# A change to a kernel

A Trainium2 kernel in raw Bass. Each change is traced through the code before it is run; then its result is given, and at the end why.

## The inputs

The reference program's inputs, by name, type and shape:

~~~text
x: float32 [32, 64, 512]
ctx_4096: float32 [32, 64, 512]
fside_Bx32xSxS2_0: float32 [32, 32, 64, 64]
mask_BxSxS2_bk0: bool [32, 64, 64]
g_xattn: float32 [1]
g_ffn: float32 [1]
L0_xattn_Wq: float32 [512, 4096]
L0_xattn_Wk: float32 [512, 4096]
L0_xattn_Wv: float32 [512, 4096]
L0_xattn_Wo: float32 [4096, 512]
L0_ffn_c1_w: float32 [16, 512]
L0_ffn_c2_w: float32 [1792, 16]
L0_ffn_w1: float32 [1792, 512]
L0_ffn_w2t: float32 [1792, 512]
~~~

## The kernel

This version passes the check below. Parts that the changes do not touch are left out, as marked.

~~~python
from contextlib import ExitStack
import numpy as np
import concourse.bass as bass
from concourse import mybir
F32 = mybir.dt.float32
F32R = mybir.dt.float32r
BF16 = mybir.dt.bfloat16
U8 = mybir.dt.uint8
ALU = mybir.AluOpType
ACT = mybir.ActivationFunctionType
AX = mybir.AxisListType
B, S, D, H, DH = 32, 64, 512, 32, 128
INTER, SPARSITY, RANK = 1792, 32, 16
P = 128
PAIRS = B * S // P
HALVES = 2
PPH = PAIRS // HALVES
HTOK = PPH * P
HPG = 2
GROUPS = H // HPG
GC = HPG * DH
ITERS = HALVES * GROUPS
CH = D // P
TB = 512
NTB = HTOK // TB
OUTS = 12
HUS = 2 * OUTS // PPH
PIECE = 1024
RAW = 3
XR = 3
SCALE = float(np.float32(1.0) / np.sqrt(np.float32(DH)))
EPS = 1e-5
MASKED = -1e37
IC = INTER // P
NBLK = INTER // SPARSITY
IB = [(0, 512), (512, 512), (1024, 512), (1536, 256)]
TGRP = [(0, 4), (4, 4), (8, 4), (12, 2)]
X2R = 5
FU = 256
SLOTS = ITERS * PPH
FIRST_SLOT = -PPH
POOL_CONSTS = 4 + SPARSITY
def pieces():
    start = [("wk", 0, PIECE)] + [("ctx", c, PIECE) for c in range(CH)] + [("wv", 0, PIECE)]
    out = [(*q, FIRST_SLOT - 1, "act", "dve") for q in start]
    for s in range(FIRST_SLOT, SLOTS):
        it, i = divmod(s, PPH)
        for at, kind, nxt in ((1, "wq", 1), (4, "wo", 1), (3, "wk", 2), (6, "wv", 2)):
            if i == at and it + nxt < ITERS:
                out.append((kind, it + nxt, PIECE, s, "dve", "pool"))
        if s in (xn_base(1) - 2, xn_base(1) - 1):
            c = CH + 2 * (s - xn_base(1) + 2)
            out += [("ctx", c, PIECE, s, "dve", "dve"), ("ctx", c + 1, PIECE, s, "dve", "dve")]
        if it == ITERS - 1 and i == 0:
            out += [("c1", 0, CH * P, s, "dve", "pool"), ("c2", 0, PIECE, s, "dve", "dve"),
                    ("c2", 1, INTER - PIECE, s, "dve", "dve")]
        if it == ITERS - 1 and 1 <= i < 5:
            out += [("w1", n, PIECE, s, "dve", "dve" if n % 2 else "pool")
                    for n in range(2 * i - 2, min(2 * i, 7))]
    out += [("w2", n, PIECE, SLOTS + 3, "dve", "pool") for n in range(7)]
    return out
def ffn_uses():
    turn = [0, 0]
    def two(base, i, use):
        turn[i] += 1
        return (use, base + (turn[i] - 1) % 2)
    out = [two(0, 0, ("x", 0)), two(0, 0, ("x", 1)), two(0, 0, ("t", 0))]
    out += [two(0, 0, ("sel", 0, k)) for k in range(4)]
    out += [two(0, 0, ("h", 0, k)) for k in range(4)]
    for j in range(PAIRS):
        for k in range(4):
            if j == 0:
                out.append((("sel", 1, k), 2 + k % 2))
            if j and k == 0:
                out.append((("out", j - 1), 6))
            out.append(two(4, 1, ("ht", j, k)))
            if j % 2 == 0 and j + 3 < PAIRS and k == 1:
                out += [two(4, 1, ("x", j + 2)), two(4, 1, ("x", j + 3))]
        if j % 2 == 0 and j + 3 < PAIRS:
            out.append((("t", j // 2 + 1), 7))
        for k in range(4):
            if j + 1 < PAIRS:
                out.append((("h", j + 1, k), k % 2))
            if j + 2 < PAIRS:
                out.append((("sel", j + 2, k), 2 + k % 2))
    out.append((("out", PAIRS - 1), 6))
    return out
def xn_base(half):
    return PPH * (GROUPS * half - 1)
def x_tiles():
    out = []
    for s in range(FIRST_SLOT - 1, SLOTS + 3):
        for half in range(HALVES):
            j = s - xn_base(half)
            if 0 <= j < 4:
                out += [("ln", PPH * half + 2 * j, s), ("ln", PPH * half + 2 * j + 1, s)]
            p = s - 3 - PPH * (GROUPS * (half + 1) - 1)
            if 0 <= p < PPH:
                out.append(("res", PPH * half + p, s))
    return out
def psw_uses():
    out = []
    for s in range(FIRST_SLOT, SLOTS + 2):
        if 0 <= s - 2 < SLOTS:
            out.append(("wo", s - 2))
        for half in range(HALVES):
            j = s - xn_base(half)
            if 0 <= j < 4:
                out += [("xn", PPH * half + 2 * j), ("xn", PPH * half + 2 * j + 1)]
    return out
def build(nc, x, ctx_t, bias, mask, gates, wq, wk, wv, wo, c1, c2, w1, w2, out):
    PIECES = pieces()
    piece_no = {(q[0], q[1]): n for n, q in enumerate(PIECES)}
    F_USES = ffn_uses()
# ... lines 115 to 120 left out
    XT = x_tiles()
    xt_no = {(k, t): n for n, (k, t, _) in enumerate(XT)}
    PSW = psw_uses()
    psw_no = {u: n for n, u in enumerate(PSW)}
    n_psw = len(PSW)
    LN_TILES = PAIRS
    x1_dram = nc.dram_tensor("x1_between_halves", [PAIRS, P, D], F32, kind="Internal").ap()
    with ExitStack() as whole:
        def sb(stack, name, shape, dt):
            return stack.enter_context(nc.sbuf_tensor(name, shape, dt))
        def sem(name):
            return whole.enter_context(nc.semaphore(name))
        bank = [whole.enter_context(nc.psum_tensor(f"bank{i}", [P, 512], F32)) for i in range(8)]
        ident = sb(whole, "ident", [P, P], F32)
        raw = [sb(whole, f"raw{i}", [P, PIECE], F32) for i in range(RAW)]
# ... lines 136 to 144 left out
        with ExitStack() as st:
            xnt = [sb(st, f"xnt_{n}", [P, CH, HTOK], F32R) for n in ("hi", "lo")]
            ctxt = [sb(st, f"ctxt_{n}", [P, CH, HTOK], F32R) for n in ("hi", "lo")]
            wkvq = {k: [sb(st, f"{k}_{n}", [P, CH, GC], F32R) for n in ("hi", "lo")]
                    for k in ("wk", "wv", "wq")}
            kt, v, bias_in = [None] * 2, [None] * 2, [None] * 2
            for i in range(2):
                kt[i] = sb(st, f"kt{i}", [P, HPG, HTOK], F32)
                v[i] = sb(st, f"v{i}", [P, PPH, GC], F32)
                bias_in[i] = sb(st, f"bias_in{i}", [P, PPH, HPG * S], F32)
            qt = sb(st, "qt", [P, HPG, HTOK], F32)
            acc = sb(st, "attn_sum", [P, PPH, D], F32)
            wo_s = [[sb(st, f"wo{i}_{n}", [P, HPG, D], F32R) for n in ("hi", "lo")] for i in range(2)]
            cxo = [[sb(st, f"attn_t{i}_{n}", [P, HPG, P], F32R) for n in ("hi", "lo")] for i in range(2)]
            mask_in = sb(st, "mask_in", [P, PAIRS, S], U8)
            mask_add = sb(st, "mask_add", [P, PAIRS, S], BF16)
            valid = sb(st, "row_has_key", [P, PAIRS], F32)
            bm = [sb(st, f"bias_mask{i}", [P, HPG, S], F32) for i in range(2)]
            sc = [sb(st, f"scores{i}", [P, HPG, S], F32) for i in range(2)]
            ex = [sb(st, f"exp{i}", [P, HPG, S], F32) for i in range(2)]
            negmax = [sb(st, f"negmax{i}", [P, HPG], F32) for i in range(2)]
            rsum = [sb(st, f"rowsum{i}", [P, HPG], F32) for i in range(2)]
            rinv = [sb(st, f"rowinv{i}", [P, HPG], F32) for i in range(2)]
            pb = [sb(st, f"probs_blockdiag{i}", [P, HPG, P], F32) for i in range(2)]
            pt = [sb(st, f"probs_t{i}", [P, HPG, P], F32) for i in range(2)]
            xt = [sb(st, f"x_tile{i}", [P, D], F32) for i in range(XR)]
        with ExitStack() as st:
            w1s = [sb(st, f"w1_{n}", [P, CH * INTER], F32R) for n in ("hi", "lo")]
            c1s = [sb(st, f"c1_{n}", [P, CH, P], F32R) for n in ("hi", "lo")]
            c2s = sb(st, "c2_stacked", [P, INTER], F32R)
            xft, ts, x2 = [None] * 2, [None] * 2, [None] * X2R
            def per_unit(i):
                xft[i] = [sb(st, f"xft{i}_{n}", [P, CH, FU], F32R) for n in ("hi", "lo")]
                ts[i] = sb(st, f"low_rank_stacked{i}", [P, FU], F32R)
                x2[2 * i:2 * i + 2] = [sb(st, f"x1_tile{n}", [P, D], F32) for n in (2 * i, 2 * i + 1)]
# ... lines 180 to 190 left out
        raw_in = [sem(f"dma_raw{i}") for i in range(RAW)]
# ... lines 192 to 196 left out
        x1_out = [sem(f"dma_x1_store{i}") for i in range(PPH)]
        out_sem = [sem(f"dma_out{i}") for i in range(X2R)]
        pe_proj = sem("pe_proj")
        pe_score = sem("pe_score")
# ... lines 201 to 211 left out
        act_hi = sem("act_hi")
# ... lines 213 to 244 left out
        block = whole.enter_context(nc.Block())
        def wait(eng, s, n):
            if n > 0:
                eng.wait_ge(s, n)
        def ring(eng, sems, n):
            eng.wait_ge(sems[n % len(sems)], 16 * (n // len(sems) + 1))
        def dest(kind, i):
            if kind == "ctx":
                return ctxt[0][:, i % CH, :], ctxt[1][:, i % CH, :]
            if kind in wkvq:
                return [t[:, :, :].rearrange("p a b -> p (a b)") for t in wkvq[kind]]
            if kind == "wo":
                return [t[:, :, :].rearrange("p a b -> p (a b)") for t in wo_s[i % 2]]
            if kind == "w1":
                return [t[:, i * PIECE:(i + 1) * PIECE] for t in w1s]
            if kind == "w2":
                return w2s[:, i, 0, :], w2s[:, i, 1, :]
            if kind == "c1":
                return [t[:, :, :].rearrange("p a b -> p (a b)") for t in c1s]
            a = i * PIECE
            b = min(a + PIECE, INTER)
            return c2s[:, a:b], c2s[:, a:b]
        def source(kind, i):
            if kind == "ctx":
                return ctx_t[i // CH, i % CH]
            if kind in ("wk", "wv", "wq", "wo"):
                return {"wk": wk, "wv": wv, "wq": wq, "wo": wo}[kind][i % GROUPS]
            if kind == "c1":
                return c1
            t = {"w1": w1, "w2": w2, "c2": c2}[kind]
            return t[:, i * PIECE:min((i + 1) * PIECE, t.shape[1])]
        def wait_dest_free(eng, kind, i):
            if kind == "ctx" and i >= CH:
                wait(eng, pe_proj, OUTS * (GROUPS - 1) + 8)
            if kind in wkvq:
                wait(eng, pe_proj, OUTS * (i - 1) + {"wk": 4, "wv": 8, "wq": 12}[kind])
            if kind == "wo" and i >= 2:
                wait(eng, pe_psw, psw_no[("wo", PPH * (i - 1) - 1)] + 1)
            if kind == "c1":
                wait_early_free(eng)
            if kind == "w2" and i == 0:
                wait_late_free(eng)
        hi_sem = {"dve": dve_hi, "act": act_hi}
        lo_sem = {"dve": dve_lo, "pool": pool_lo}
        def pieces_to(n, column):
            return sum(q[column] == PIECES[n][column] for q in PIECES[:n + 1])
        def wait_hi(eng, n):
            wait(eng, hi_sem[PIECES[n][4]], pieces_to(n, 4))
        def wait_split(eng, n):
            wait(eng, lo_sem[PIECES[n][5]], pieces_to(n, 5))
        def wait_bank_free(eng, use):
            b = f_before[use]
            if b is None:
                bk = f_bank[use]
                wait(eng, (act_proj, act_proj, dve_s, dve_s, act_pt, dve_clo, dve_psw, dve_psw)[bk],
                     (OUTS * ITERS, OUTS * ITERS, SLOTS, SLOTS, SLOTS, SLOTS, n_psw, n_psw)[bk])
            elif b[0] in ("x", "t", "out"):
                wait(eng, {"x": dve_fx, "t": dve_t, "out": dve_o}[b[0]], b[1] + 1)
            else:
                wait(eng, {"sel": act_i, "h": dve_hm, "ht": dve_hl}[b[0]], 4 * b[1] + b[2] + 1)
        def wait_early_free(eng):
            wait(eng, pe_proj, OUTS * ITERS)
            wait(eng, pe_score, PPH * (ITERS - 1))
            wait(eng, pe_pv, PPH * (ITERS - 1))
            wait(eng, pool_bm, PPH * (ITERS - 1))
        def wait_late_free(eng):
            wait(eng, pe_psw, n_psw)
            wait(eng, dve_acc, PAIRS)
            for q in x1_out:
                eng.wait_ge(q, 16 * HALVES)
        @block.sync
        def _(sp):
            todo = []
            def add(slot, order, f):
                todo.append((slot, order, len(todo), f))
            def load_piece(n):
                kind, i, cols = PIECES[n][:3]
                if n >= RAW:
                    wait_split(sp, n - RAW)
                sp.dma_start(raw[n % RAW][:, 0:cols], source(kind, i)).then_inc(raw_in[n % RAW], 16)
            def load_x(n):
                kind, t, _ = XT[n]
                if n >= XR:
                    k0, t0, _ = XT[n - XR]
                    if k0 == "ln":
                        wait(sp, dve_xn, t0 + 1)
                    else:
                        wait(sp, dve_acc, t0 + 1)
                sp.dma_start(xt[n % XR][:, :], x[t]).then_inc(xt_in[n % XR], 16)
            def load_bias(it):
                wait(sp, pool_bm, PPH * (it - 1))
                sp.dma_start(bias_in[it % 2][:, :, :], bias[it]).then_inc(bias_sem[it % 2], 16)
            def store_x1(t):
                wait(sp, dve_acc, t + 1)
                sp.dma_start(x1_dram[t], acc[:, t % PPH, :]).then_inc(x1_out[t % PPH], 16)
            def load_x2(t):
                if t >= X2R:
                    sp.wait_ge(out_sem[t % X2R], 16 * (t // X2R))
                elif t < 2:
                    wait_early_free(sp)
                elif t == 2:
                    wait_late_free(sp)
                sp.wait_ge(x1_out[t % PPH], 16 * (t // PPH + 1))
                sp.dma_start(x2[t % X2R][:, :], x1_dram[t]).then_inc(x2_in[t % X2R], 16)
            for t in range(2):
                add(PPH * (ITERS - 1), -1, lambda t=t: load_x2(t))
            for t in range(2, X2R):
                add(SLOTS + 3, -1, lambda t=t: load_x2(t))
            add(-97, 0, lambda: sp.dma_start(mask_in[:, :, :], mask).then_inc(mask_sem, 16))
            for n in range(len(PIECES)):
                add(PIECES[n - RAW][3] if n >= RAW else -99, 0, lambda n=n: load_piece(n))
            for n in range(len(XT)):
                add(XT[n - XR][2] if n >= XR else -98, 1, lambda n=n: load_x(n))
            for it in range(ITERS):
# ... lines 359 to 363 left out
            for item in todo[:2 * RAW]:
                item[3]()
            sp.dma_start(gate_in[:, :], gates).then_inc(gate_sem, 16)
            for item in todo[2 * RAW:]:
                item[3]()
            for t in range(PAIRS):
                wait(sp, dve_o, t + 1)
                sp.dma_start(out[t], x2[t % X2R][:, :]).then_inc(out_sem[t % X2R], 16)
                if t + X2R < PAIRS:
                    load_x2(t + X2R)
            for k in range(X2R):
                sp.wait_ge(out_sem[k], 16 * len(range(k, PAIRS, X2R)))
            for k in range(PPH):
                sp.wait_ge(x1_out[k], 16 * HALVES)
        @block.gpsimd
        def _(pool):
            pool.memset(ident[:, :], 0.0).then_inc(pool_own, 1)
            for i in range(2):
                pool.memset(pb[i][:, :, :], 0.0).then_inc(pool_c, 1)
            pool.memset(minus_half[:, :], -0.5).then_inc(pool_c, 1)
            for t in range(SPARSITY):
                pool.memset(rank_w[:, t:t + 1], float(SPARSITY - t)).then_inc(pool_c, 1)
            wait(pool, pool_own, 1)
            pool.affine_select(out=ident[:, :], in_=ident[:, :], compare_op=ALU.not_equal, fill=1.0,
                               base=0, pattern=[[-1, P]], channel_multiplier=1).then_inc(pool_c, 1)
            own = [1]
            def do_rstd(n):
                wait(pool, dve_stat, n + 1)
                wait(pool, dve_xn, n - 1)
                pool.tensor_scalar(veps[n % 2][:, :], mv[n % 2][:, 1:2], EPS, None, ALU.add)\
                    .then_inc(pool_own, 1)
                own[0] += 1
                wait(pool, pool_own, own[0])
                pool.tensor_tensor(rstd[n % 2][:, :], veps[n % 2][:, :], minus_half[:, :], ALU.pow)\
                    .then_inc(pool_rstd, 1)
            def do_bm(s):
                it, p = divmod(s, PPH)
                if s == 0:
                    wait(pool, dve_mask, 2)
                if p == 0:
                    ring(pool, bias_sem, it)
                wait(pool, dve_s, s - 1)
                tile = PPH * (it // GROUPS) + p
                pool.tensor_tensor(
                    bm[s % 2][:, :, :], bias_in[it % 2][:, p, :].rearrange("p (h k) -> p h k", h=HPG),
                    mask_add[:, tile, :].unsqueeze(1).broadcast_to([P, HPG, S]), ALU.add)\
                    .then_inc(pool_bm, 1)
            def do_lo(n):
                kind, i, cols = PIECES[n][:3]
                hi, lo = dest(kind, i)
                wait_hi(pool, n)
                pool.tensor_tensor(lo, raw[n % RAW][:, 0:cols], hi.bitcast(F32), ALU.subtract)\
                    .then_inc(pool_lo, 1)
            def rank(t):
                wait(pool, dve_e, t + 1)
                pool.tensor_tensor(is_max[:, :, :], is_max[:, :, :],
                                   rank_w[:, :].unsqueeze(1).broadcast_to([P, NBLK, SPARSITY]), ALU.mult)\
                    .then_inc(pool_e, 1)
            n = 0
            for s in range(FIRST_SLOT - 1, SLOTS + 4):
# ... lines 424 to 427 left out
                    do_rstd(LN_TILES)
                    do_rstd(LN_TILES + 1)
                if 0 <= s + 1 < SLOTS:
                    do_bm(s + 1)
                if s == SLOTS - 3:
                    rank(0)
                if s == SLOTS + 3:
                    do_rstd(LN_TILES + 2)
                    do_rstd(LN_TILES + 3)
                while n < len(PIECES) and PIECES[n][3] == s:
                    if PIECES[n][5] == "pool":
                        do_lo(n)
                    n += 1
                    if s == SLOTS + 3 and n == len(PIECES) - 4:
                        rank(1)
            for j in range(PAIRS):
                if j % 2 and j + 4 < PAIRS:
                    do_rstd(LN_TILES + j + 3)
                    do_rstd(LN_TILES + j + 4)
                if j + 2 < PAIRS:
                    rank(j + 2)
        @block.scalar
        def _(act):
            for n, (kind, i, cols, _, by, _) in enumerate(PIECES):
                if by == "act":
                    ring(act, raw_in, n)
                    act.activation(dest(kind, i)[0], raw[n % RAW][:, 0:cols], ACT.Copy).then_inc(act_hi, 1)
            act.wait_ge(gate_sem, 16)
            act.activation(gate[:, :], gate_in[:, :], ACT.Tanh).then_inc(act_gate, 1)
            def evac(n):
                it, k = divmod(n, OUTS)
                wait(act, pe_proj, n + 1)
                b = bank[n % 2][:, :]
                if k < 4:
                    tb, h = divmod(k, HPG)
                    wait(act, pe_score, PPH * (it - 1))
                    o = kt[it % 2][:, h, tb * TB:(tb + 1) * TB]
                elif k < 8:
                    j = k - 4
                    wait(act, pe_pv, PPH * (it - 1))
                    o = v[it % 2][:, 2 * j:2 * j + 2, :].rearrange("p a b -> p (a b)")
                else:
                    tb, h = divmod(k - 8, HPG)
                    wait(act, pe_score, PPH * (it - 1) + (tb + 1) * (TB // P))
                    o = qt[:, h, tb * TB:(tb + 1) * TB]
                act.activation(o, b, ACT.Copy).then_inc(act_proj, 1)
            def exps(s):
                wait(act, dve_max, s + 1)
                wait(act, dve_p, s - 1)
                for h in range(HPG):
                    last = act.activation(ex[s % 2][:, h, :], sc[s % 2][:, h, :], ACT.Exp,
                                          bias=negmax[s % 2][:, h:h + 1], scale=1.0,
                                          accum_out=rsum[s % 2][:, h:h + 1])
                last.then_inc(act_exp, 1)
            def probs_t(s):
                wait(act, pe_pt, s + 1)
                wait(act, pe_pv, s - 1)
                act.activation(pt[s % 2][:, :, :].rearrange("p a b -> p (a b)"), bank[4][:, 0:HPG * P],
                               ACT.Copy).then_inc(act_pt, 1)
            def chi(s):
                wait(act, pe_pv, s + 1)
                if s >= 2:
                    wait(act, pe_psw, psw_no[("wo", s - 2)] + 1)
                act.activation(cxo[s % 2][0][:, :, :].rearrange("p a b -> p (a b)"),
                               bank[5][:, 0:HPG * P], ACT.Copy).then_inc(act_chi, 1)
            def xhi(t):
                n = psw_no[("xn", t)]
                wait(act, pe_psw, n + 1)
                if t >= PPH:
                    wait(act, pe_proj, OUTS * GROUPS)
                p = t % PPH
                act.activation(xnt[0][:, :, p * P:(p + 1) * P],
                               bank[6 + n % 2][:, :].rearrange("p (c t) -> p c t", c=CH),
                               ACT.Copy).then_inc(act_xhi, 1)
            def fx_hi(t):
                wait(act, pe_x, t + 1)
                wait(act, pe_h, 4 * (2 * (t // 2) - 2))
                u, a = divmod(t, 2)
                act.activation(xft[u % 2][0][:, :, a * P:(a + 1) * P],
                               bank[f_bank[("x", t)]][:, :].rearrange("p (c t) -> p c t", c=CH),
                               ACT.Copy).then_inc(act_fx, 1)
            def sel(t, k):
                wait(act, dve_e, t)
                a, w = IB[k]
                wait(act, pe_i, 4 * t + k + 1)
                act.activation(pick[:, a:a + w], bank[f_bank[("sel", t, k)]][:, 0:w], ACT.Copy)\
                    .then_inc(act_i, 1)
            def ht_hi(t, k):
                a, w = TGRP[k]
                wait(act, pe_ht, 4 * t + k + 1)
                if t:
                    wait(act, pe_ou, 4 * (t - 1) + k + 1)
                act.activation(hmt[0][:, a:a + w, :].rearrange("p a b -> p (a b)"),
                               bank[f_bank[("ht", t, k)]][:, 0:w * P], ACT.Copy).then_inc(act_h, 1)
            for s in range(FIRST_SLOT, SLOTS + 2):
                it, i = divmod(s, PPH)
# ... lines 524 to 548 left out
                    chi(s - 1)
                if done[2] is not None:
                    evac(done[2])
                if s == SLOTS - PPH + 3:
                    sel(0, 2)
                    sel(0, 3)
            wait_late_free(act)
            for j in range(PAIRS):
                for k in range(4):
                    if j == 0:
                        sel(1, k)
                    ht_hi(j, k)
                    if j % 2 == 0 and j + 3 < PAIRS and k == 1:
                        fx_hi(j + 2)
                        fx_hi(j + 3)
                for k in range(4):
                    if j + 2 < PAIRS:
                        sel(j + 2, k)
        @block.vector
        def _(dve):
            step = [0]
            def link(ins):
                step[0] += 1
                ins.then_inc(dve_step, 1)
                return step[0]
            def after(n):
                dve.wait_ge(dve_step, n)
            def masks():
                dve.wait_ge(mask_sem, 16)
                dve.tensor_scalar(mask_add[:, :, :], mask_in[:, :, :], -MASKED, MASKED, ALU.mult, ALU.add)\
                    .then_inc(dve_mask, 1)
                dve.tensor_reduce(valid[:, :], mask_in[:, :, :], AX.X, ALU.max).then_inc(dve_mask, 1)
            def split(n):
                kind, i, cols, _, by_hi, by_lo = PIECES[n]
                hi, lo = dest(kind, i)
                r = raw[n % RAW][:, 0:cols]
                if by_hi == "dve":
                    wait_dest_free(dve, kind, i)
                    ring(dve, raw_in, n)
                    dve.tensor_copy(hi, r).then_inc(dve_hi, 1)
                if by_lo == "dve":
                    wait_hi(dve, n)
                    if kind != "c2":
                        dve.tensor_tensor(lo, r, hi.bitcast(F32), ALU.subtract).then_inc(dve_lo, 1)
                        return
                    for q in (32, 96):
                        rows = slice(q, q + 32)
                        last = dve.tensor_tensor(lo[rows], r[rows], hi[rows].bitcast(F32), ALU.subtract)
                    last.then_inc(dve_lo, 1)
            def ln_stats(n, src):
                wait(dve, dve_xn, n - 1)
                wait(dve, pool_rstd, n - 1)
                a = link(dve.bn_stats(stats[n % 2][:, :], src))
                after(a)
                dve.bn_aggr(mv[n % 2][:, :], stats[n % 2][:, :]).then_inc(dve_stat, 1)
            def ln_norm(n, src, transposed, k):
                wait(dve, pool_rstd, n + 1)
                wait(dve, transposed, k)
                dve.tensor_scalar(xn[n % 2][:, :], src, mv[n % 2][:, 0:1], rstd[n % 2][:, :],
                                  ALU.subtract, ALU.mult).then_inc(dve_xn, 1)
            def scores(s):
                wait(dve, pe_score, s + 1)
                wait(dve, pool_bm, s + 1)
                wait(dve, act_exp, s - 1)
                dve.scalar_tensor_tensor(out=sc[s % 2][:, :, :],
                                         in0=bank[2 + s % 2][:, 0:HPG * S].rearrange("p (h k) -> p h k", h=HPG),
                                         scalar=SCALE, in1=bm[s % 2][:, :, :],
                                         op0=ALU.mult, op1=ALU.add).then_inc(dve_s, 1)
                wait(dve, dve_s, s + 1)
                dve.tensor_reduce(negmax[s % 2][:, :], sc[s % 2][:, :, :], AX.X, ALU.max, negate=True)\
                    .then_inc(dve_max, 1)
# ... lines 620 to 633 left out
            def clo(s):
                wait(dve, act_chi, s + 1)
                hi, lo = (t[:, :, :].rearrange("p a b -> p (a b)") for t in cxo[s % 2])
                dve.tensor_tensor(lo, bank[5][:, 0:HPG * P], hi.bitcast(F32), ALU.subtract)\
                    .then_inc(dve_clo, 1)
# ... lines 639 to 657 left out
            def xlo(t):
                n = psw_no[("xn", t)]
                p = t % PPH
                wait(dve, act_xhi, t + 1)
                dve.tensor_tensor(xnt[1][:, :, p * P:(p + 1) * P],
                                  bank[6 + n % 2][:, :].rearrange("p (c t) -> p c t", c=CH),
                                  xnt[0][:, :, p * P:(p + 1) * P].bitcast(F32), ALU.subtract)\
                    .then_inc(dve_psw, 1)
            L = LN_TILES
            def f_ln(ts_):
                for t in ts_:
                    ring(dve, x2_in, t)
                    ln_stats(L + t, x2[t % X2R][:, :])
                for t in ts_:
                    if t >= 2:
                        ln_norm(L + t, x2[t % X2R][:, :], pe_x, t - 1)
                    else:
                        ln_norm(L + t, x2[t % X2R][:, :], pe_psw, psw_no[("xn", PAIRS - 2 + t)] + 1)
            def fx_lo(t):
                u, a = divmod(t, 2)
                wait(dve, act_fx, t + 1)
                dve.tensor_tensor(xft[u % 2][1][:, :, a * P:(a + 1) * P],
                                  bank[f_bank[("x", t)]][:, :].rearrange("p (c t) -> p c t", c=CH),
                                  xft[u % 2][0][:, :, a * P:(a + 1) * P].bitcast(F32), ALU.subtract)\
                    .then_inc(dve_fx, 1)
            def low_rank(u):
                wait(dve, pe_t, u + 1)
                wait(dve, pe_i, 4 * 2 * (u - 1))
                b = bank[f_bank[("t", u)]]
                a = link(dve.tensor_copy(ts[u % 2][:, :], b[:, 0:FU]))
                after(a)
                dve.tensor_tensor(ts[u % 2][64:128, :], b[64:128, 0:FU],
                                  ts[u % 2][64:128, :].bitcast(F32), ALU.subtract).then_inc(dve_t, 1)
            blk = pick[:, :].rearrange("p (n k) -> p n k", k=SPARSITY)
            mx_done = [0]
            def block_max(t, k):
                a, w = IB[k]
                wait(dve, act_i, 4 * t + k + 1)
                mx_done[0] = link(dve.tensor_reduce(
                    m1[:, a // SPARSITY:(a + w) // SPARSITY],
                    blk[:, a // SPARSITY:(a + w) // SPARSITY, :], AX.X, ALU.max))
            def mark_max(t):
                after(mx_done[0])
                wait(dve, dve_oh, t)
                dve.tensor_tensor(is_max[:, :, :], blk, m1[:, :].unsqueeze(2).broadcast_to([P, NBLK, SPARSITY]),
                                  ALU.is_equal).then_inc(dve_e, 1)
            def block_rank(t):
                wait(dve, pool_e, t + 1)
                mx_done[0] = link(dve.tensor_reduce(m2[:, :], is_max[:, :, :], AX.X, ALU.max))
            def first_max(t):
                after(mx_done[0])
                wait(dve, dve_hm, 4 * (t - 1))
                dve.tensor_tensor(first[t % 2][:, :, :], is_max[:, :, :],
                                  m2[:, :].unsqueeze(2).broadcast_to([P, NBLK, SPARSITY]),
                                  ALU.is_equal).then_inc(dve_oh, 1)
            def pick_h(t, k):
                a, w = IB[k]
                wait(dve, pe_h, 4 * t + k + 1)
                wait(dve, dve_oh, t + 1)
                wait(dve, pe_ht, 4 * (t - 1) + 4)
                dve.scalar_tensor_tensor(
                    out=hm[:, a:a + w], in0=bank[f_bank[("h", t, k)]][:, 0:w], scalar=0.0,
                    in1=first[t % 2][:, :, :].rearrange("p a b -> p (a b)")[:, a:a + w],
                    op0=ALU.max, op1=ALU.mult).then_inc(dve_hm, 1)
            def ht_lo(t, k):
                a, w = TGRP[k]
                wait(dve, act_h, 4 * t + k + 1)
                hi, lo = (x[:, a:a + w, :].rearrange("p a b -> p (a b)") for x in hmt)
                dve.tensor_tensor(lo, bank[f_bank[("ht", t, k)]][:, 0:w * P], hi.bitcast(F32), ALU.subtract)\
                    .then_inc(dve_hl, 1)
            def finish(t):
                wait(dve, pe_ou, 4 * t + 4)
                dve.scalar_tensor_tensor(out=x2[t % X2R][:, :], in0=bank[6][:, :], scalar=gate[:, 1:2],
                                         in1=x2[t % X2R][:, :], op0=ALU.mult, op1=ALU.add)\
                    .then_inc(dve_o, 1)
            n = 0
            for s in range(FIRST_SLOT - 1, SLOTS + 4):
# ... lines 735 to 770 left out
                if s == FIRST_SLOT + 4:
                    masks()
                if 0 <= s - 1 < SLOTS:
                    clo(s - 1)
                if early == 0:
                    f_ln((0, 1))
                if early == 4:
                    for k in range(4):
                        block_max(0, k)
                    mark_max(0)
                if early == 5:
                    block_rank(0)
                    first_max(0)
            f_ln((2, 3))
            for j in range(PAIRS):
                nxt = j + 1 < PAIRS
                prep = j % 2 == 0 and j + 3 < PAIRS
                if j == 0:
                    for k in range(4):
                        block_max(1, k)
                        ht_lo(0, k)
                        if k == 1:
                            fx_lo(2)
                            fx_lo(3)
                        if k == 3:
                            mark_max(1)
                    low_rank(1)
                    while n < len(PIECES):
                        split(n)
                        n += 1
                    block_rank(1)
                    first_max(1)
                else:
                    ht_lo(j, 0)
                    if nxt:
                        block_rank(j + 1)
                    ht_lo(j, 1)
                    if nxt:
                        first_max(j + 1)
                    if prep:
                        fx_lo(j + 2)
                        fx_lo(j + 3)
                    ht_lo(j, 2)
                    if prep:
                        low_rank(j // 2 + 1)
                    ht_lo(j, 3)
                    finish(j - 1)
                for k in range(4):
                    if nxt:
                        pick_h(j + 1, k)
                    if j + 2 < PAIRS:
                        block_max(j + 2, k)
                    if k == 2 and j % 2 and j + 4 < PAIRS:
                        f_ln((j + 3, j + 4))
                if j + 2 < PAIRS:
                    mark_max(j + 2)
            finish(PAIRS - 1)
        @block.tensor
        def _(pe):
            def three(o, a, b, first_mm, last_mm):
                pe.matmul(o, a[0], b[0], start=first_mm, stop=False)
                pe.matmul(o, a[0], b[1], start=False, stop=False)
                return pe.matmul(o, a[1], b[0], start=False, stop=last_mm)
            def hi_lo(ts_, *idx):
                return [t[idx] for t in ts_]
# ... lines 836 to 864 left out
            def scores(s):
                it, p = divmod(s, PPH)
                if p == 0:
                    wait(pe, act_proj, OUTS * (it + 1))
                wait(pe, dve_s, s - 1)
                for q in range(2):
                    cols = slice(p * P + q * S, p * P + (q + 1) * S)
                    for h in range(HPG):
                        mm = pe.matmul(bank[2 + s % 2][q * S:(q + 1) * S, h * S:(h + 1) * S],
                                       qt[:, h, cols], kt[it % 2][:, h, cols], start=True, stop=True)
                mm.then_inc(pe_score, 1)
            def probs_t(s):
                wait(pe, dve_p, s + 1)
                wait(pe, act_pt, s)
                for h in range(HPG):
                    mm = pe.transpose(bank[4][:, h * P:(h + 1) * P], pb[s % 2][:, h, :], ident[:, :])
                mm.then_inc(pe_pt, 1)
            def attend(s):
                it, p = divmod(s, PPH)
                wait(pe, act_pt, s + 1)
                wait(pe, dve_clo, s)
                for h in range(HPG):
                    mm = pe.matmul(bank[5][:, h * P:(h + 1) * P], v[it % 2][:, p, h * DH:(h + 1) * DH],
                                   pt[s % 2][:, h, :], start=True, stop=True)
                mm.then_inc(pe_pv, 1)
            def project_out(s):
                it = s // PPH
                n = psw_no[("wo", s)]
                wait(pe, dve_psw, n - 1)
                if s % PPH == 0:
                    wait_split(pe, piece_no[("wo", it)])
                wait(pe, dve_clo, s + 1)
                for h in range(HPG):
                    mm = three(bank[6 + n % 2][:, :], hi_lo(cxo[s % 2], full, h, full),
                               hi_lo(wo_s[it % 2], full, h, full), h == 0, h == HPG - 1)
                mm.then_inc(pe_psw, 1)
            def transpose_x(t):
                n = psw_no[("xn", t)]
                wait(pe, dve_psw, n - 1)
                wait(pe, dve_xn, t + 1)
                for c in range(CH):
                    mm = pe.transpose(bank[6 + n % 2][:, c * P:(c + 1) * P], xn[t % 2][:, c * P:(c + 1) * P],
                                      ident[:, :])
                mm.then_inc(pe_psw, 1)
            def f_transpose_x(t):
                wait_bank_free(pe, ("x", t))
                wait(pe, dve_xn, LN_TILES + t + 1)
                for c in range(CH):
                    mm = pe.transpose(bank[f_bank[("x", t)]][:, c * P:(c + 1) * P],
                                      xn[t % 2][:, c * P:(c + 1) * P], ident[:, :])
                mm.then_inc(pe_x, 1)
            def low_rank(u):
                wait_bank_free(pe, ("t", u))
                wait(pe, dve_fx, 2 * u + 2)
                if u == 0:
                    wait_split(pe, piece_no[("c1", 0)])
                for c in range(CH):
                    mm = three(bank[f_bank[("t", u)]][:, 0:FU], hi_lo(c1s, full, c, full),
                               hi_lo(xft[u % 2], full, c, full), c == 0, c == CH - 1)
                mm.then_inc(pe_t, 1)
            def selector(t, k):
                u, a = divmod(t, 2)
                wait_bank_free(pe, ("sel", t, k))
                wait(pe, dve_t, u + 1)
                if t == 0 and k == 0:
                    wait_split(pe, piece_no[("c2", 1)])
                c0, w = IB[k]
                pe.matmul(bank[f_bank[("sel", t, k)]][:, 0:w], ts[u % 2][:, a * P:(a + 1) * P],
                          c2s[:, c0:c0 + w], start=True, stop=True).then_inc(pe_i, 1)
            def hidden(t, k, cs):
                u, a = divmod(t, 2)
                c0, w = IB[k]
                if cs[0] == 0:
                    wait_bank_free(pe, ("h", t, k))
                    wait(pe, dve_fx, t + 1)
                    if t == 0:
                        for n in range(c0 * CH // PIECE, (c0 + w) * CH // PIECE):
                            wait_split(pe, piece_no[("w1", n)])
                for c in cs:
                    col = c0 * CH + c * w
# ... lines 945 to 949 left out
            def transpose_h(t, k):
                a, w = TGRP[k]
                wait_bank_free(pe, ("ht", t, k))
                wait(pe, dve_hm, 4 * t + k + 1)
                for c in range(a, a + w):
                    mm = pe.transpose(bank[f_bank[("ht", t, k)]][:, (c - a) * P:(c - a + 1) * P],
                                      hm[:, c * P:(c + 1) * P], ident[:, :])
                mm.then_inc(pe_ht, 1)
            def output(t, k):
                a, w = TGRP[k]
                if k == 0:
                    wait_bank_free(pe, ("out", t))
                wait(pe, dve_hl, 4 * t + k + 1)
                if t == 0:
                    for n in range(a // 2, (a + w + 1) // 2):
                        wait_split(pe, piece_no[("w2", n)])
                for c in range(a, a + w):
                    o = (c % 2) * D
                    wh, wl = (w2s[:, c // 2, q, o:o + D] for q in range(2))
                    mm = three(bank[6][:, :], hi_lo(hmt, full, c, full), (wh, wl), c == 0, c == IC - 1)
                mm.then_inc(pe_ou, 1)
            def filler(i, u):
                if i == 1 and u:
                    f_transpose_x(u - 1)
                if i == 2 and u == 1:
                    low_rank(0)
                if i == 3 and u:
                    selector(0, 2 * u - 2)
                    selector(0, 2 * u - 1)
                if i >= 4:
                    hidden(0, i - 4, ((0,), (1, 2), (3,))[u])
# ... lines 981 to 1001 left out
                    j = s - xn_base(half)
                    if 0 <= j < 4:
                        transpose_x(PPH * half + 2 * j)
                        transpose_x(PPH * half + 2 * j + 1)
            for j in range(PAIRS):
                prep = j % 2 == 0 and j + 3 < PAIRS
                for k in range(4):
                    if j == 0:
                        selector(1, k)
                    if j:
                        output(j - 1, k)
                    transpose_h(j, k)
                    if prep and k == 1:
                        f_transpose_x(j + 2)
                        f_transpose_x(j + 3)
                if prep:
                    low_rank(j // 2 + 1)
                for k in range(4):
                    if j + 1 < PAIRS:
# ... lines 1021 to 1025 left out
_ORDER = ["x", "ctx_t", "bias", "mask", "gates", "wq", "wk", "wv", "wo", "c1", "c2", "w1", "w2"]
def layouts(a):
    def cols(w):
        return w.reshape(CH, P, GROUPS, GC).transpose(2, 1, 0, 3).reshape(GROUPS, P, CH * GC)
    gates = np.concatenate([np.broadcast_to(a["g_xattn"].reshape(1, 1), (P, 1)),
# ... lines 1031 to 1034 left out
    c1 = np.zeros((D, 4, 32), np.float32)
    c1[:, :, :RANK] = a["L0_ffn_c1_w"].T[:, None, :]
    c2 = np.zeros((4, 32, INTER), np.float32)
    c2[:, :RANK, :] = a["L0_ffn_c2_w"].T[None]
    w1 = a["L0_ffn_w1"].T.reshape(CH, P, INTER).transpose(1, 0, 2)
# ... lines 1040 to 1054 left out
def kernel(**inputs):
# ... lines 1056 to 1060 left out
    for name in _ORDER:
        a = np.ascontiguousarray(laid[name])
        arrays[f"in_{name}"] = a
        args.append(nc.dram_tensor(f"in_{name}", a.shape, mybir.dt.from_np(a.dtype), kind="ExternalInput").ap())
    out = nc.dram_tensor("out_0", [PAIRS, P, D], F32, kind="ExternalOutput").ap()
# ... lines 1066 to 1069 left out
~~~

## The check

Each version is built for the chip and then run in the instruction-level simulator with its race detector on. The run must end, and the outputs must be finite and agree with the reference within bounds. A version can fail by a data race, a semaphore race, a deadlock, NaN or inf, wrong values, a read of memory that it has not written, or a refusal by the build. The simulator fills memory that was never written with NaN and refuses most reads of bytes that still belong to an earlier tile.

## Change 1, to the kernel above

~~~diff
--- before.py
+++ after.py
@@ -52,12 +52,12 @@
             c = CH + 2 * (s - xn_base(1) + 2)
             out += [("ctx", c, PIECE, s, "dve", "dve"), ("ctx", c + 1, PIECE, s, "dve", "dve")]
         if it == ITERS - 1 and i == 0:
-            out += [("c1", 0, CH * P, s, "dve", "pool"), ("c2", 0, PIECE, s, "dve", "dve"),
-                    ("c2", 1, INTER - PIECE, s, "dve", "dve")]
+            out += [("c1", 0, CH * P, s, "act", "pool"), ("c2", 0, PIECE, s, "act", "dve"),
+                    ("c2", 1, INTER - PIECE, s, "act", "dve")]
         if it == ITERS - 1 and 1 <= i < 5:
-            out += [("w1", n, PIECE, s, "dve", "dve" if n % 2 else "pool")
+            out += [("w1", n, PIECE, s, "act", "dve" if n % 2 else "pool")
                     for n in range(2 * i - 2, min(2 * i, 7))]
-    out += [("w2", n, PIECE, SLOTS + 3, "dve", "pool") for n in range(7)]
+    out += [("w2", n, PIECE, SLOTS + 3, "act", "pool" if n % 2 else "dve") for n in range(7)]
     return out
 def ffn_uses():
     turn = [0, 0]
@@ -68,13 +68,15 @@
     out += [two(0, 0, ("sel", 0, k)) for k in range(4)]
     out += [two(0, 0, ("h", 0, k)) for k in range(4)]
     for j in range(PAIRS):
+        if j == 0:
+            out += [two(4, 1, ("x", 2)), two(4, 1, ("x", 3))]
         for k in range(4):
             if j == 0:
                 out.append((("sel", 1, k), 2 + k % 2))
             if j and k == 0:
                 out.append((("out", j - 1), 6))
             out.append(two(4, 1, ("ht", j, k)))
-            if j % 2 == 0 and j + 3 < PAIRS and k == 1:
+            if j and j % 2 == 0 and j + 3 < PAIRS and k == 1:
                 out += [two(4, 1, ("x", j + 2)), two(4, 1, ("x", j + 3))]
         if j % 2 == 0 and j + 3 < PAIRS:
             out.append((("t", j // 2 + 1), 7))
@@ -148,12 +150,16 @@
             wkvq = {k: [sb(st, f"{k}_{n}", [P, CH, GC], F32R) for n in ("hi", "lo")]
                     for k in ("wk", "wv", "wq")}
             kt, v, bias_in = [None] * 2, [None] * 2, [None] * 2
-            for i in range(2):
+            def per_iteration(i):
                 kt[i] = sb(st, f"kt{i}", [P, HPG, HTOK], F32)
+                if i:
+                    qt[0] = sb(st, "qt", [P, HPG, HTOK], F32)
                 v[i] = sb(st, f"v{i}", [P, PPH, GC], F32)
                 bias_in[i] = sb(st, f"bias_in{i}", [P, PPH, HPG * S], F32)
-            qt = sb(st, "qt", [P, HPG, HTOK], F32)
-            acc = sb(st, "attn_sum", [P, PPH, D], F32)
+            qt = [None]
+            per_iteration(0)
+            per_iteration(1)
+            qt = qt[0]
             wo_s = [[sb(st, f"wo{i}_{n}", [P, HPG, D], F32R) for n in ("hi", "lo")] for i in range(2)]
             cxo = [[sb(st, f"attn_t{i}_{n}", [P, HPG, P], F32R) for n in ("hi", "lo")] for i in range(2)]
             mask_in = sb(st, "mask_in", [P, PAIRS, S], U8)
@@ -168,6 +174,7 @@
             pb = [sb(st, f"probs_blockdiag{i}", [P, HPG, P], F32) for i in range(2)]
             pt = [sb(st, f"probs_t{i}", [P, HPG, P], F32) for i in range(2)]
             xt = [sb(st, f"x_tile{i}", [P, D], F32) for i in range(XR)]
+            acc = sb(st, "attn_sum", [P, PPH, D], F32)
         with ExitStack() as st:
             w1s = [sb(st, f"w1_{n}", [P, CH * INTER], F32R) for n in ("hi", "lo")]
             c1s = [sb(st, f"c1_{n}", [P, CH, P], F32R) for n in ("hi", "lo")]
@@ -284,6 +291,9 @@
                 wait_early_free(eng)
             if kind == "w2" and i == 0:
                 wait_late_free(eng)
+            if kind == "w2" and i == 4:
+                for q in x1_out:
+                    eng.wait_ge(q, 16 * HALVES)
         hi_sem = {"dve": dve_hi, "act": act_hi}
         lo_sem = {"dve": dve_lo, "pool": pool_lo}
         def pieces_to(n, column):
@@ -307,11 +317,11 @@
             wait(eng, pe_score, PPH * (ITERS - 1))
             wait(eng, pe_pv, PPH * (ITERS - 1))
             wait(eng, pool_bm, PPH * (ITERS - 1))
+        def wait_k_q_free(eng):
+            wait(eng, pe_score, SLOTS)
         def wait_late_free(eng):
             wait(eng, pe_psw, n_psw)
             wait(eng, dve_acc, PAIRS)
-            for q in x1_out:
-                eng.wait_ge(q, 16 * HALVES)
         @block.sync
         def _(sp):
             todo = []
@@ -343,13 +353,13 @@
                 elif t < 2:
                     wait_early_free(sp)
                 elif t == 2:
-                    wait_late_free(sp)
+                    wait_k_q_free(sp)
                 sp.wait_ge(x1_out[t % PPH], 16 * (t // PPH + 1))
                 sp.dma_start(x2[t % X2R][:, :], x1_dram[t]).then_inc(x2_in[t % X2R], 16)
             for t in range(2):
                 add(PPH * (ITERS - 1), -1, lambda t=t: load_x2(t))
             for t in range(2, X2R):
-                add(SLOTS + 3, -1, lambda t=t: load_x2(t))
+                add(SLOTS, -1, lambda t=t: load_x2(t))
             add(-97, 0, lambda: sp.dma_start(mask_in[:, :, :], mask).then_inc(mask_sem, 16))
             for n in range(len(PIECES)):
                 add(PIECES[n - RAW][3] if n >= RAW else -99, 0, lambda n=n: load_piece(n))
@@ -431,7 +441,7 @@
                     do_bm(s + 1)
                 if s == SLOTS - 3:
                     rank(0)
-                if s == SLOTS + 3:
+                if s == SLOTS + 1:
                     do_rstd(LN_TILES + 2)
                     do_rstd(LN_TILES + 3)
                 while n < len(PIECES) and PIECES[n][3] == s:
@@ -448,10 +458,17 @@
                     rank(j + 2)
         @block.scalar
         def _(act):
-            for n, (kind, i, cols, _, by, _) in enumerate(PIECES):
-                if by == "act":
-                    ring(act, raw_in, n)
-                    act.activation(dest(kind, i)[0], raw[n % RAW][:, 0:cols], ACT.Copy).then_inc(act_hi, 1)
+            n = [0]
+            def his(s):
+                while n[0] < len(PIECES) and PIECES[n[0]][3] == s:
+                    kind, i, cols, _, by, _ = PIECES[n[0]]
+                    if by == "act":
+                        wait_dest_free(act, kind, i)
+                        ring(act, raw_in, n[0])
+                        act.activation(dest(kind, i)[0], raw[n[0] % RAW][:, 0:cols], ACT.Copy)\
+                            .then_inc(act_hi, 1)
+                    n[0] += 1
+            his(FIRST_SLOT - 1)
             act.wait_ge(gate_sem, 16)
             act.activation(gate[:, :], gate_in[:, :], ACT.Tanh).then_inc(act_gate, 1)
             def evac(n):
@@ -552,13 +569,19 @@
                 if s == SLOTS - PPH + 3:
                     sel(0, 2)
                     sel(0, 3)
+                his(s)
+            wait_k_q_free(act)
+            fx_hi(2)
+            fx_hi(3)
             wait_late_free(act)
             for j in range(PAIRS):
                 for k in range(4):
                     if j == 0:
                         sel(1, k)
                     ht_hi(j, k)
-                    if j % 2 == 0 and j + 3 < PAIRS and k == 1:
+                    if j == 0 and k == 1:
+                        his(SLOTS + 3)
+                    if j and j % 2 == 0 and j + 3 < PAIRS and k == 1:
                         fx_hi(j + 2)
                         fx_hi(j + 3)
                 for k in range(4):
@@ -774,6 +797,8 @@
                     clo(s - 1)
                 if early == 0:
                     f_ln((0, 1))
+                if s == SLOTS + 1:
+                    f_ln((2, 3))
                 if early == 4:
                     for k in range(4):
                         block_max(0, k)
@@ -781,7 +806,8 @@
                 if early == 5:
                     block_rank(0)
                     first_max(0)
-            f_ln((2, 3))
+            fx_lo(2)
+            fx_lo(3)
             for j in range(PAIRS):
                 nxt = j + 1 < PAIRS
                 prep = j % 2 == 0 and j + 3 < PAIRS
@@ -789,9 +815,6 @@
                     for k in range(4):
                         block_max(1, k)
                         ht_lo(0, k)
-                        if k == 1:
-                            fx_lo(2)
-                            fx_lo(3)
                         if k == 3:
                             mark_max(1)
                     low_rank(1)
@@ -802,18 +825,18 @@
                     first_max(1)
                 else:
                     ht_lo(j, 0)
-                    if nxt:
-                        block_rank(j + 1)
                     ht_lo(j, 1)
-                    if nxt:
-                        first_max(j + 1)
                     if prep:
                         fx_lo(j + 2)
                         fx_lo(j + 3)
+                    if nxt:
+                        block_rank(j + 1)
                     ht_lo(j, 2)
+                    if nxt:
+                        first_max(j + 1)
+                    ht_lo(j, 3)
                     if prep:
                         low_rank(j // 2 + 1)
-                    ht_lo(j, 3)
                     finish(j - 1)
                 for k in range(4):
                     if nxt:
@@ -1005,13 +1028,16 @@
                         transpose_x(PPH * half + 2 * j + 1)
             for j in range(PAIRS):
                 prep = j % 2 == 0 and j + 3 < PAIRS
+                if j == 0:
+                    f_transpose_x(2)
+                    f_transpose_x(3)
                 for k in range(4):
                     if j == 0:
                         selector(1, k)
                     if j:
                         output(j - 1, k)
                     transpose_h(j, k)
-                    if prep and k == 1:
+                    if j and prep and k == 1:
                         f_transpose_x(j + 2)
                         f_transpose_x(j + 3)
                 if prep:
~~~

### Trace

**Step 1. The hunks, in order.**
- `pieces()`: the hi halves of c1, c2, w1 and w2 move from "dve" to "act" (`dve_hi` to `act_hi`). The lo half of w2 becomes pool for odd n and DVE for even n.
- `ffn_uses()`: ("x",2) and ("x",3) move ahead of ("ht",0,0) in banks 4 and 5.
- SBUF: `qt` goes between `kt1` and `v1`, and `acc` goes last.
- `wait_dest_free`: w2 piece 4 gains the `x1_out` wait, and `wait_late_free` loses it. `wait_k_q_free` is new.
- `load_x2`: t=2 waits on `wait_k_q_free`, and tiles 2 to 4 are queued at slot SLOTS.
- Pool: `do_rstd` for tiles 2 and 3 moves to SLOTS+1.
- Scalar: `his(s)` replaces the opening loop. `fx_hi(2)` and `fx_hi(3)` come before `wait_late_free`, and `his(SLOTS + 3)` follows `ht_hi(0,1)`.
- Vector: `f_ln((2,3))` moves to SLOTS+1, `fx_lo(2)` and `fx_lo(3)` go before the j loop, and the j>0 order is shuffled.
- Tensor: `f_transpose_x(2)` and `f_transpose_x(3)` go before k=0 of j=0.

**Step 2. Numbers.** PAIRS=16, PPH=8, HTOK=1024, ITERS=32, SLOTS=256, RAW=3. The w2 pieces are the last seven; call them W0 to W6. Their lo writers are DVE, pool, DVE, pool, DVE, pool, DVE.

**Step 3. Does the SBUF reordering free what the new waits claim?** From the start of the attention stack, `xnt`, `ctxt` and `wkvq` take 90112 bytes. Then come `kt0` 90112–98304, `v0` to 106496, `bias_in0` to 110592, `kt1` to 118784 and `qt` to 126976. `kt1` and `qt` thus form one 16384-byte stretch, last read by the scores matmuls, and `pe_score >= 256` covers those. `per_unit(1)` is 8192+1024+4096 = 13312 bytes, and the fifth x2 tile adds 2048, for 15360, which fits such a stretch. Where the FFN tensors after `per_unit` start is left out, so the exact overlay stays open.

**Step 4. Is the dropped `x1_out` wait in `wait_late_free` replaced?** `acc` is what those stores read. It now sits at the end of the stack, and `if kind == "w2" and i == 4:` restores the wait before the later w2 pieces. ScalarE takes the pieces in order, so 5 and 6 are behind it too. Whether piece 3 stops short of `acc` depends on the unseen FFN offsets.

**Step 5. Do the new early hi copies on ScalarE wait for their bytes?** For c1 at slot 248, `wait_dest_free(act, ...)` runs `wait_early_free`: `pe_proj` 384, `pe_score` 248, `pe_pv` 248, `pool_bm` 248. c2 and w1 follow on the same engine. Just before, `chi(247)` already waited for `pe_pv` 248. The lo writers take `wait_hi`, which now picks `act_hi` through `hi_sem`, and `pieces_to` counts by that column. The raw slot is reloaded only after the lo, which itself comes after the hi. No unordered access shows here.

**Step 6. Is the earlier LayerNorm for tiles 2 and 3 ordered?** `ln_norm(L+2)` waits for `pe_x >= 1` before rewriting `xn[0]`, and `do_rstd` for tile L+2 waits for `dve_stat`. Pool reaches it at SLOTS+1, the slot in which DVE now makes the stats. Tensor's `f_transpose_x(2)` waits for `dve_xn`, and its bank through `wait_bank_free`. `fx_hi(2)` waits for `pe_x >= 3`. This part agrees across engines.

**Step 7. Can `his(SLOTS + 3)` finish where it stands?** ScalarE at j=0 issues `sel(1,0)`, `ht_hi(0,0)`, `sel(1,1)`, `ht_hi(0,1)`, then `his(SLOTS + 3)`, and only then `sel(1,2)`, `ht_hi(0,2)`, `sel(1,3)`, `ht_hi(0,3)`. ScalarE's queue is strict FIFO, as the Trainium skill's page on PSUM states, so nothing behind `his` can pass it.

Inside `his`, W0, W1 and W2 need raw slots freed by w1 pieces 4, 5 and 6, which is possible. W3 needs `ring(act, raw_in, n)` for its own load. SP issues that load after `wait_split(sp, n - RAW)`, which is the lo of W0. W0 has n=0, so the new tuple `"pool" if n % 2 else "dve"` gives it to DVE. The question becomes when DVE runs `split(W0)`.

**Step 8. DVE at j=0.** The printed order is, for k = 0..3, `block_max(1,k)` then `ht_lo(0,k)`, then `mark_max(1)`, `low_rank(1)`, and after those `while n < len(PIECES): split(n)`. At k=2, `block_max(1,2)` waits for `act_i >= 4*1+2+1 = 7`. The seventh increment is `sel(1,2)`, which sits behind `his` on ScalarE. `ht_lo(0,2)` likewise needs `act_h >= 3` from `ht_hi(0,2)`, also behind it.

If the w2 splits run in this trailing loop, the ring closes: ScalarE waits for the W3 load, SP for the W0 lo on DVE, DVE for `sel(1,2)` on ScalarE.

**Step 9. Could DVE split W0 earlier, in the omitted lines 735–770?** That slot loop runs to SLOTS+3, the slot of the w2 pieces, so it has to be tested. In that case `split(W0)` waits for W0's `act_hi`, issued after `ht_hi(0,1)` and `ht_hi(0,0)`. Those need `transpose_h(0,0)` on TensorE, which takes `wait_bank_free(pe, ("ht", 0, 0))`.

In the new `ffn_uses`, ("x",2) and ("x",3) take the two banks of the 4/5 pair, then ("ht",0,0) takes the bank of ("x",2). With `f_before` naming the bank's previous use, as its use in `wait_bank_free` implies, TensorE waits for `dve_fx >= 3`. That is `fx_lo(2)`, printed after the slot loop. DVE would then be blocked before `fx_lo(2)`, and the ring closes again.

The old code also rules out an early full split: the hi of W6 on DVE needed pool's lo of W3, which followed `rank(1)`, which waits for `mark_max(1)` later on DVE. The trailing loop is therefore where these splits live.

**Step 10. Does the old arrangement show what was lost?** Before, DVE made the hi halves after `mark_max(1)` and pool made every lo, so ScalarE never waited on w2. Now ScalarE makes all seven in one run while half of the lo work sits behind ScalarE's own later results. Three raw buffers cannot cover seven pieces; four loads depend on earlier lo halves. Pool's part does not help: `rank(1)` after W2 waits for `dve_e >= 2`, also behind DVE's stall.

**Step 11. Remaining places.** In the j>0 shuffle, `block_rank` now follows `ht_lo(j,1)` and waits on pool's `rank(j+1)`, which waits only for `mark_max(j+1)`, issued one round earlier, so no cycle appears there. `low_rank` after `ht_lo(j,3)` needs `fx_lo`, which precedes it.

**Step 12. Weighing.** The cycle in steps 7 and 8 holds on every schedule, because each engine issues in its own order, and step 9 closes the alternative placement. The unseen overlay could hide a race, but nothing printed shows one. The forecast is a hang at the start of the FFN loop: ScalarE on the raw load of w2 piece 3, SP on the lo of w2 piece 0, DVE on `act_i` 7.

Verdict before the run: it deadlocks (chance of passing: 4 in 100).

### Result

The version deadlocked.

~~~text
DeadlockException: Deadlock detected!
simulate(): machine quiescent with 14 timeline(s) still parked — deadlock:
  Core 0: ACT waits for SP, SP waits for DVE, DVE waits for ACT.
  Core 0: ACT is stuck at I-5460 (Activation, kernel.py:468): dma_raw2 (Sem102) is 784 and must be >= 800. SP I-524 (DMACopy, kernel.py:334) would add 16, but SP is stuck at it; 1 more instruction would add to it.
  Core 0: SP is stuck at I-524 (DMACopy, kernel.py:334): dve_lo (Sem140) is 15 and must be >= 16. DVE I-10711 (TensorTensor, kernel.py:615) would add 1, but come
~~~

## Trying a fix

Steps 7 and 8 found it: ACT lacks W3's load, piece 149 (`dma_raw2` 784 of 800), and SP lacks W0's lo (`dve_lo` 15 of 16). The message is cut before DVE's stall. `his(SLOTS + 3)` is moved behind `sel(1,3)` and `ht_hi(0,3)`; all-pool lo halves alone would still meet `rank(1)`.

~~~diff
--- before.py
+++ after.py
@@ -580,9 +580,9 @@
                         sel(1, k)
                     ht_hi(j, k)
-                    if j == 0 and k == 1:
-                        his(SLOTS + 3)
                     if j and j % 2 == 0 and j + 3 < PAIRS and k == 1:
                         fx_hi(j + 2)
                         fx_hi(j + 3)
+                if j == 0:
+                    his(SLOTS + 3)
                 for k in range(4):
                     if j + 2 < PAIRS:
~~~

With all four `sel(1,k)` and `ht_hi(0,k)` ahead of the w2 run, DVE reaches `mark_max(1)`, `low_rank(1)` and the splits, and pool passes `rank(1)`. W3 to W6 can then reuse the three raw buffers while both lo writers progress. No count or SBUF size changes. The remaining risk is a race in the new SBUF overlay, whose FFN offsets are partly unseen and which the hang may have hidden, so a pass is likely but not sure. Chance of passing: 77 in 100.

The patched version passed the check.

The patched version passes, which agrees with the ring found in the trace; it was not run on a chip. The patch cures the fault: the hi copies stay on ScalarE and the lo halves stay shared. It gives up starting the w2 hi copies between the two halves of the j=0 loop. That DVE splits the w2 pieces in its trailing loop rests partly on left-out lines 735 to 770. No other printed place shows the same slip.

## Why change 1 failed

Deciding rule, from the code and the Trainium skill's statement on its PSUM page that ScalarE's queue is strict FIFO: a wait may not depend on a result issued later on the same queue. Before the change, DVE made the w2 hi halves after `mark_max(1)` and Pool made every w2 lo half, so ScalarE had no w2 raw load of its own to wait for. A chip would hang too.

The trace in hindsight. The forecast was right, and steps 7 and 8 decided it. Step 9 argued past left-out lines about where DVE splits the w2 pieces; the `dve_lo` count confirms that the first w2 lo had not run. In step 10, "ScalarE never waited on w2" holds for direct waits only: `ht_hi(1,k)` waits for `pe_ou`, which `output(0,k)` raises after it has waited for w2 lo halves. Steps 3 and 4 left the SBUF overlay open because the FFN offsets are not printed. The patched version showed no conflict there in the simulator, though that settles nothing about the chip. The trace named no second fault, and the run of the patched version showed none.

To carry over. When copies out of a ring of buffers move to another engine's in-order queue, follow the ring past its last buffer, and check that nothing that frees a buffer waits, directly or through other engines, for a result issued later on the copying engine.
